# The kernel's tail: which queue loads the rows of the small expert tiles, and how the last sequence is normalised and stored

A Trainium2 kernel in raw Bass, reviewed for correctness before it was run.

## The reference

~~~python
import numpy as np
import jax
import jax.numpy as jnp
def _softmax(x, axis=-1):
    return jax.nn.softmax(x, axis=axis)
def _gelu(x):
    return jax.nn.gelu(x, approximate=True)
def _silu(x):
    return jax.nn.silu(x)
def _sigmoid(x):
    return jax.nn.sigmoid(x)
def _layernorm(x, axis=-1, eps=1e-05):
    m = jnp.mean(x, axis=axis, keepdims=True)
    v = jnp.var(x, axis=axis, keepdims=True)
    return (x - m) / jnp.sqrt(v + eps)
def _scatter_add(tgt, idx, src, axis=0):
    return tgt.at[idx].add(src)
def _segment_sum(src, seg, n):
    return jax.ops.segment_sum(src, seg, n)
kernel_name = 'mk_seq_postln_d1_jaxref_r8_889007'
def setup_inputs(seed: int=0):
    np.random.seed(seed)
    _w = jnp.asarray
    def _L0_attn_setup():
        import jax, jax.numpy as jnp
        import numpy as np
        D_MODEL = 128
        N_HEADS = 16
        LAMBDA = 0.5
        EPS = 1e-09
        key = jax.random.key(seed)
        ks = jax.random.split(key, 5)
        B, L, D = (2, 256, D_MODEL)
        scale = 1.0 / np.sqrt(D)
        return {'x': jax.random.normal(ks[0], (B, L, D), dtype=jnp.float32), 'Wq': jax.random.normal(ks[1], (D, D), dtype=jnp.float32) * scale, 'bq': jnp.zeros((D,), dtype=jnp.float32), 'Wk': jax.random.normal(ks[2], (D, D), dtype=jnp.float32) * scale, 'bk': jnp.zeros((D,), dtype=jnp.float32), 'Wv': jax.random.normal(ks[3], (D, D), dtype=jnp.float32) * scale, 'bv': jnp.zeros((D,), dtype=jnp.float32), 'Wo': jax.random.normal(ks[4], (D, D), dtype=jnp.float32) * scale, 'bo': jnp.zeros((D,), dtype=jnp.float32)}
    _L0_attn_in = _L0_attn_setup()
    def _L0_ffn_setup():
        import jax, jax.numpy as jnp
        import numpy as np
        JITTER_EPS = 0.01
        def phi_routing(logits, jitter_eps=JITTER_EPS):
            m, sel = jax.lax.top_k(logits, 2)
            T, E = logits.shape
            m1 = m[:, :1]
            factor1 = jnp.maximum(jnp.abs(logits), m1)
            mask1 = (m1 - logits) / factor1 > 2.0 * jitter_eps
            p1 = jax.nn.softmax(jnp.where(mask1, -jnp.inf, logits), axis=-1)
            mult1 = jnp.take_along_axis(p1, sel[:, :1], axis=-1)
            m2 = m[:, 1:2]
            factor2 = jnp.maximum(jnp.abs(logits), m2)
            mask2 = (m2 - logits) / factor2 > 2.0 * jitter_eps
            drop_top1 = jnp.arange(E)[None, :] == sel[:, :1]
            p2 = jax.nn.softmax(jnp.where(mask2 | drop_top1, -jnp.inf, logits), axis=-1)
            mult2 = jnp.take_along_axis(p2, sel[:, 1:2], axis=-1)
            return (jnp.concatenate([mult1, mult2], axis=-1), sel)
        key = jax.random.key(seed)
        k = jax.random.split(key, 5)
        B, S, H, F, E = (1, 64, 128, 512, 8)
        return {'hidden_states': jax.random.normal(k[0], (B, S, H), jnp.float32), 'gate_w': jax.random.normal(k[1], (E, H), jnp.float32) * 0.02, 'w1': jax.random.normal(k[2], (E, F, H), jnp.float32) * 0.02, 'w2': jax.random.normal(k[3], (E, H, F), jnp.float32) * 0.02, 'w3': jax.random.normal(k[4], (E, F, H), jnp.float32) * 0.02}
    _L0_ffn_in = _L0_ffn_setup()
    _d = {'L0_attn_x': _L0_attn_in['x'], 'L0_attn_Wq': _L0_attn_in['Wq'], 'L0_attn_bq': _L0_attn_in['bq'], 'L0_attn_Wk': _L0_attn_in['Wk'], 'L0_attn_bk': _L0_attn_in['bk'], 'L0_attn_Wv': _L0_attn_in['Wv'], 'L0_attn_bv': _L0_attn_in['bv'], 'L0_attn_Wo': _L0_attn_in['Wo'], 'L0_attn_bo': _L0_attn_in['bo'], 'L0_ffn_gate_w': _L0_ffn_in['gate_w'], 'L0_ffn_w1': _L0_ffn_in['w1'], 'L0_ffn_w2': _L0_ffn_in['w2'], 'L0_ffn_w3': _L0_ffn_in['w3']}
    _x0 = _d['L0_attn_x']
    _d['L0_attn_x'] = jax.random.normal(jax.random.fold_in(jax.random.key(seed), 1), (16, 512, 128), dtype=_x0.dtype)
    del _x0
    return _d
def reference(L0_attn_x, L0_attn_Wq, L0_attn_bq, L0_attn_Wk, L0_attn_bk, L0_attn_Wv, L0_attn_bv, L0_attn_Wo, L0_attn_bo, L0_ffn_gate_w, L0_ffn_w1, L0_ffn_w2, L0_ffn_w3):
    def _L0_attn_ref(x, Wq, bq, Wk, bk, Wv, bv, Wo, bo):
        import jax, jax.numpy as jnp
        import numpy as np
        D_MODEL = 128
        N_HEADS = 16
        LAMBDA = 0.5
        EPS = 1e-09
        B, L, D = x.shape
        H = N_HEADS
        dk = D // H
        def heads(y):
            return y.reshape(B, L, H, dk).transpose(0, 2, 1, 3)
        Q = heads(x @ Wq.T + bq)
        K = heads(x @ Wk.T + bk)
        V = heads(x @ Wv.T + bv)
        scores = jnp.einsum('bhqd,bhkd->bhqk', Q, K) / jnp.sqrt(jnp.float32(dk))
        probs = jax.nn.softmax(scores, axis=-1)
        intervened = probs.at[:, :, :, 0].set(0.0)
        denom = jnp.clip(intervened.sum(axis=-1, keepdims=True), 1e-09, None)
        intervened = intervened / denom
        combined = probs + LAMBDA * (intervened - probs)
        attn_out = jnp.einsum('bhqk,bhkd->bhqd', combined, V)
        attn_out = attn_out.transpose(0, 2, 1, 3).reshape(B, L, D)
        return attn_out @ Wo.T + bo
    def _L0_ffn_ref(hidden_states, gate_w, w1, w2, w3):
        import jax, jax.numpy as jnp
        import numpy as np
        JITTER_EPS = 0.01
        def phi_routing(logits, jitter_eps=JITTER_EPS):
            m, sel = jax.lax.top_k(logits, 2)
            T, E = logits.shape
            m1 = m[:, :1]
            factor1 = jnp.maximum(jnp.abs(logits), m1)
            mask1 = (m1 - logits) / factor1 > 2.0 * jitter_eps
            p1 = jax.nn.softmax(jnp.where(mask1, -jnp.inf, logits), axis=-1)
            mult1 = jnp.take_along_axis(p1, sel[:, :1], axis=-1)
            m2 = m[:, 1:2]
            factor2 = jnp.maximum(jnp.abs(logits), m2)
            mask2 = (m2 - logits) / factor2 > 2.0 * jitter_eps
            drop_top1 = jnp.arange(E)[None, :] == sel[:, :1]
            p2 = jax.nn.softmax(jnp.where(mask2 | drop_top1, -jnp.inf, logits), axis=-1)
            mult2 = jnp.take_along_axis(p2, sel[:, 1:2], axis=-1)
            return (jnp.concatenate([mult1, mult2], axis=-1), sel)
        B, S, H = hidden_states.shape
        E = w1.shape[0]
        x = hidden_states.reshape(-1, H)
        logits = x @ gate_w.T
        routing_weights, selected = phi_routing(logits)
        T = x.shape[0]
        wte = jnp.zeros((T, E), x.dtype).at[jnp.arange(T)[:, None], selected].add(routing_weights)
        out = jnp.zeros_like(x)
        for e in range(E):
            h = jax.nn.silu(x @ w1[e].T) * (x @ w3[e].T)
            out = out + wte[:, e:e + 1] * (h @ w2[e].T)
        return out.reshape(B, S, H)
    x = L0_attn_x
    x = _layernorm(x + _L0_attn_ref(x, L0_attn_Wq, L0_attn_bq, L0_attn_Wk, L0_attn_bk, L0_attn_Wv, L0_attn_bv, L0_attn_Wo, L0_attn_bo), axis=-1)
    x = _layernorm(x + _L0_ffn_ref(x, L0_ffn_gate_w, L0_ffn_w1, L0_ffn_w2, L0_ffn_w3), axis=-1)
    return x
_drawn_inputs = setup_inputs
def setup_inputs(seed=0):
    import zlib
    import numpy as np
    out = dict(_drawn_inputs(seed))
    spreads = {'L0_attn_bq': (0.0, 0.756),
     'L0_attn_bk': (0.0, 0.8),
     'L0_attn_bv': (0.0, 0.1),
     'L0_attn_bo': (0.0, 0.1)}
    factors = {'L0_ffn_gate_w': 3.968, 'L0_ffn_w1': 3.481, 'L0_ffn_w2': 3.463, 'L0_ffn_w3': 3.464}
    for name, (base, spread) in spreads.items():
        noise = np.random.default_rng([zlib.crc32(name.encode()), seed]).standard_normal(out[name].shape)
        drawn = base * np.exp(spread * noise) if base else spread * noise
        out[name] = jnp.asarray(drawn.astype(out[name].dtype))
    for name, factor in factors.items():
        out[name] = (out[name] * factor).astype(out[name].dtype)
    return out
~~~

## The kernel before

This version passed the check below.

Parts that the change does not touch are left out, as marked.

~~~python
from contextlib import ExitStack
import numpy as np
import concourse.bass as bass
from concourse import mybir
P = 128
NB, L, D = 16, 512, 128
NH = 16
DK = D // NH
NT = NB * L
QC = L // P
HG = 4
NG = NH // HG
VW = 32
PARTS = 3
KR = PARTS * PARTS * DK
KPLANES = 2 * PARTS
MB = 3
MR = 2
E, F = 8, 512
FC = F // P
HALVES = 2
TK = HALVES * P
REGION = NT + TK
FULL = 2 * NT // TK - (E - 1)
TILES = FULL + (2 * NT - FULL * TK) // P + E - 1
ROUTED = NB - 3
FIRST = 2 * ROUTED * L // TK - (E - 1)
ROW = 132
SKIP = 1 << 20
IDLE = 24
WARMING = (16, 96)
EPS = 1e-5
JITTER2 = 0.02
SCALE = float(1.0 / np.sqrt(np.float32(DK)))
BIG = 3.0e38
def layer(nc, xT, x, wqT, wkT, wvT, woT, bq, bk, bv, bo, gateT, w1T, w3T, w2T, out):
    f32, bf16, i32 = mybir.dt.float32, mybir.dt.bfloat16, mybir.dt.int32
    ALU, ACT, AXX = mybir.AluOpType, mybir.ActivationFunctionType, mybir.AxisListType.X
    q_parts_d = nc.dram_tensor("q_parts_d", [2, PARTS, DK, NH * L], bf16).ap()
    k_parts_d = nc.dram_tensor("k_parts_d", [2, KPLANES, DK, NH * L], bf16).ap()
    y_d = nc.dram_tensor("y_d", [2 * NT, D], f32).ap()
    rows_d = nc.dram_tensor("rows_d", [E * REGION + E * TK, ROW], f32).ap()
# ... lines 43 to 46 left out
    with ctx:
        def sb(name, shape, dt=f32):
            return ctx.enter_context(nc.sbuf_tensor(name + "_sb", shape, dt))
        def sem(name):
            return ctx.enter_context(nc.semaphore(name))
        regions = [sb(f"region{n}", [P, E * F]) for n in range(4)]
        QS = [regions[n][:, :].bitcast(bf16).rearrange("p (h q) -> p h q", h=NH) for n in (0, 1)]
        KS = [regions[n][:, :].bitcast(bf16).rearrange("p (h q) -> p h q", h=NH) for n in (2, 3)]
        W1, W3, W2 = regions[0], regions[2], regions[1]
        pt_flat = [sb(f"probs{n}", [P, HG * QC * L]) for n in range(2)]
        PT = [t[:, :].rearrange("p (j c q) -> p j c q", j=HG, c=QC) for t in pt_flat]
# ... lines 58 to 72 left out
        QM, KM = ([t[:, n, :] for n in range(MB)] for t in maxima_sb)
        full = [sb(f"full_{n}", [P, L]) for n in "qk"]
        qk_parts = [sb(f"{n}_parts", [P, PARTS, L], bf16) for n in "qk"]
        VE = [sb(f"values{n}", [P, QC, NH, VW]) for n in range(2)]
# ... lines 77 to 81 left out
        TN = sb("TN", [P, NG, L // VW, VW])
# ... lines 83 to 91 left out
        LL = sb("logits", [P, 2, QC, E])
# ... lines 93 to 97 left out
        H = sb("H", [P, 2, QC, E])
# ... lines 99 to 111 left out
        XE = [sb(f"sent{n}", [P, QC, 2, ROW]) for n in range(2)]
# ... lines 113 to 126 left out
        def psum(name, banks):
            return ctx.enter_context(nc.psum_tensor(name, [P, banks, L], f32))
# ... lines 129 to 133 left out
        RING, YRING = 6, 3
        values_flat = VE[0][:, :, :, :].rearrange("p c h v -> p (c h v)")
        XG = [values_flat[:, n * HALVES * ROW:(n + 1) * HALVES * ROW].rearrange("p (w r) -> p w r", w=HALVES)
              for n in range(RING)]
        parts_flat = [t[:, :, :].rearrange("p t q -> p (t q)").bitcast(f32) for t in qk_parts]
        XGT = [parts_flat[1][:, n * TK:(n + 1) * TK] for n in range(2)]
        XB = [QM[0].bitcast(f32), QM[1].bitcast(f32),
              values_flat[:, RING * HALVES * ROW:RING * HALVES * ROW + TK], parts_flat[1][:, 2 * TK:3 * TK]]
        BRING = len(XB)
        at = 0
        SG = [carve(0, at + n * FC * TK, FC * TK).rearrange("p (c q) -> p c q", c=FC) for n in range(2)]
        at += 2 * FC * TK
        HH = [carve(0, at + n * FC * TK, FC * TK).rearrange("p (c q) -> p c q", c=FC) for n in range(2)]
        at += 2 * FC * TK
        YO = [carve(0, at + n * TK, TK).rearrange("p (w d) -> p w d", w=HALVES) for n in range(YRING)]
# ... lines 149 to 154 left out
        FRING, RRING, FSTATS = 8, 7, 4
# ... lines 156 to 158 left out
        RES = [regions[3][:, n * L:(n + 1) * L].rearrange("p (c d) -> p c d", c=QC) for n in range(RRING)]
# ... lines 160 to 164 left out
        f_vareps, f_negmean, f_rstd, f_shift = (statistics(8 + n, 1).rearrange("p (n c) -> p n c", n=FSTATS)
                                                for n in range(4))
        sum_ps = [mx_ps[:, n, :] for n in range(4)] + [t[:, 0, :] for t in ring_ps]
        SUMS_HELD = len(sum_ps)
        s_weights_qk, s_weights_qk_last = sem("weights_qk"), 16 * 2
# ... lines 170 to 181 left out
        s_maxima_in, MAXIMA_LOADS = [sem(f"maxima_operands_loaded{n}") for n in range(MB)], 16 * 2 * 2
        s_v_step = sem("values_without_key0")
        s_mx_ready, s_mx_done = sem("mx_ready"), sem("mx_done")
        s_m_split, s_m_split_step = sem("m_split"), sem("m_split_step")
        s_m_loaded = [sem(f"m_loaded{n}") for n in range(2)]
        s_ring_ready, s_ring_done = sem("ring_ready"), sem("ring_done")
        s_pv_ready, s_acc_drained = sem("pv_ready"), sem("acc_drained")
        s_norm, s_at = sem("norm_step"), sem("attn_transposed")
        s_xb, s_ysum = sem("x_plus_bo"), sem("residual_sum")
        s_ln, s_rstd = sem("ln_step"), sem("rstd_done")
        s_rt, s_expd, s_offs = sem("route_step"), sem("expd_done"), sem("offsets_step")
        s_chosen = sem("chosen_halves_added")
        s_place, s_places = sem("place_added"), sem("places_by_choice")
        s_sent_step, s_scattered = sem("sent_x"), sem("scattered")
        s_tab, s_tab_done = sem("table_step"), sem("table_done")
        s_ends, s_pad = sem("expert_ends"), sem("padding_stored")
        s_w13, s_w2 = sem("expert_weights_in"), sem("expert_weights_out")
        s_xg = [sem(f"xg_loaded{n}") for n in range(RING)]
        s_xb_in = [sem(f"row_blocks_loaded{n}") for n in range(BRING)]
        s_turned = sem("rows_turned")
        s_up, s_lin, s_silu, s_h = sem("up_ready"), sem("lin_ready"), sem("silu_done"), sem("h_done")
        s_w_copied = sem("tile_weights_copied")
        s_y_ready, s_y = sem("y_ready"), sem("y_drained")
        s_y_out = [sem(f"y_scattered{n}") for n in range(YRING)]
        s_f_in = [sem(f"final_loaded{n}") for n in range(FRING)]
        s_f_step, s_f_rstd, s_f_sum = sem("final_step"), sem("final_rstd"), sem("final_sum")
        s_f_norm = sem("final_norm")
        s_f_stored = [sem(f"final_stored{n}") for n in range(RRING)]
        s_f_vareps = sem("final_vareps")
        UNITS, STEPS = NB * NG, 2 * QC
        PERIODS = range(-2, NB * NG)
        def is_unit(u):
            return 0 <= u < UNITS
        def is_seq(b):
            return 0 <= b < NB
        BEHIND = {(0, 3): ("k1", 2), (1, 3): ("v0", 1), (1, 5): ("v1", 1), (1, 7): ("px", -2),
                  (2, 5): ("wo0", -1), (2, 7): ("wo1", -1), (3, 3): ("q0", 3), (3, 5): ("q1", 3), (3, 7): ("k0", 3)}
        BEFORE = (("q0", 0), ("q1", 0), ("k0", 0), ("k1", 0))
        ONCE = {(-2, 1): ("gc", 0), (-2, 2): ("gw", 0), (-2, 3): ("v0", 0), (-2, 4): ("v1", 0), (-2, 5): ("q0", 1),
                (-2, 6): ("q1", 1), (-2, 7): ("k0", 1), (-1, 0): ("k1", 1)}
        ROUTE = {(0, 0): range(0, 3), (0, 2): range(3, 6), (0, 4): range(6, 9), (1, 0): range(9, 10), (1, 4): range(10, 12),
                 (2, 0): range(12, 14), (2, 4): range(14, 16), (3, 4): range(16, 17)}
        ring_at, ring_count = {}, 0
        for what in BEFORE:
            ring_at[what] = ring_count
            ring_count += 1
        for p in PERIODS:
            for k in range(STEPS):
# ... lines 230 to 244 left out
        TAIL_RING = {(1, 1): ("px", NB - 2), (5, 0): ("wo0", NB - 1), (5, 1): ("wo1", NB - 1),
                     (15, 1): ("px", NB - 1)}
        TAIL = ring_count
# ... lines 248 to 267 left out
        def score_keys(b, g):
            first = k_parts_d[b % 2, 1:1 + PARTS, :, HG * g * L:HG * (g + 1) * L]
            return bass.AP(first.tensor, first.offset, [[NH * L, PARTS * DK], [DK * NH * L, PARTS], [1, HG * L]])
        def maxima_rows(t, u, r):
            return t[u % MB][r:P:2, :]
        def maxima_queries(u):
            b, g = divmod(u, NG)
            first = q_parts_d[b % 2, 0:2, :, HG * g * L:HG * (g + 1) * L]
            return bass.AP(first.tensor, first.offset, [[L, HG], [NH * L, 2 * DK], [1, L]])
        def maxima_keys(u, r):
            b, g = divmod(u, NG)
            first = k_parts_d[b % 2, r:r + 2, :, HG * g * L:HG * (g + 1) * L]
            return bass.AP(first.tensor, first.offset, [[L, HG], [NH * L, 2 * DK], [1, L]])
        def split_no(b, which):
            return 2 * (b - 1) + which
        def split_done(b, which):
            return (s_first_split, 8 - which) if b == 0 else (s_split, split_no(b, which) + 1)
        def halves(t):
            return HALVES if t < FULL else 1
        def rows_in(t):
            return s_xg[t % RING], 16 * (t // RING + 1)
        def blocks_in(t):
            return s_xb_in[t % BRING], 16 * (P // VW) * (t // BRING + 1)
        def blocks(t):
            return XB[t % BRING][:, 0:P * halves(t)]
        def rows_out(t):
            return s_y_out[t % YRING], 16 * sum(halves(n) for n in range(t % YRING, t + 1, YRING))
        def is_tile(t):
            return 0 <= t < TILES
        SPARE, SENT = 16, 16 * 2 * QC
        NORM, LN, RSTD, RT, SENT_STEPS, OFFS = 8, QC, 9, 17, QC + 3, QC + 1
        block = ctx.enter_context(nc.Block())
        @block.sync
        def _(sp):
            def load_xT(b):
                if is_seq(b - 2):
                    sp.wait_ge(s_ring_ready, ring_at["v1", b - 2] + 1)
                sp.dma_start(xT_sb[b % 2][:, :], xT[:, b * L:(b + 1) * L]).then_inc(s_xT[b % 2], 16)
            load_xT(0)
# ... lines 307 to 332 left out
            def load_maxima(u):
                b, g = divmod(u, NG)
                if g == 0:
                    for which in range(2):
                        sp.wait_ge(*(stored(b, which) if b > 0 else first_stored(which)))
                if u >= MB:
                    sp.wait_ge(s_mx_ready, QC * (u - MB + 1))
# ... lines 340 to 410 left out
            def pad_end(e):
                sp.wait_ge(s_ends, 1)
                end = sp.value_load(end_i[0:1, e:e + 1], min_val=0, max_val=E * REGION - TK)
                sp.dma_start(rows_d[bass.ds(end, P), :], padrow[:, :]).then_inc(s_pad, 16)
            load_x(NB - 1)
            sp.wait_ge(s_scattered, SPARE + SENT * ROUTED)
# ... lines 417 to 419 left out
            def first_row(t):
                return sp.value_load(row0_i[0:1, t:t + 1], min_val=0, max_val=E * REGION + (E - 1) * TK)
            def load_blocks(t, row):
                if t >= BRING:
                    sp.wait_ge(s_turned, t - BRING + 1)
                elif t == BRING - 1:
                    sp.wait_ge(*stored(NB - 1, 1))
                for i in range(P // VW):
                    sp.dma_start(blocks(t)[VW * i:VW * (i + 1), :].rearrange("s (j r) -> s j r", r=VW),
                                 rows_d[bass.ds(row, P * halves(t)), VW * i:VW * (i + 1)].rearrange("(j s) r -> s j r", s=VW))\
                      .then_inc(s_xb_in[t % BRING], 16)
            def load_rows(t, row):
                if t >= RING:
                    sp.wait_ge(*rows_out(t - RING))
                sp.dma_start(XG[t % RING][:, 0:halves(t), :], rows_d[bass.ds(row, P * halves(t)), :]
                             .rearrange("(w p) r -> p w r", p=P)).then_inc(s_xg[t % RING], 16)
            first_rows = []
            for t in range(TILES + 2):
                if t == 2:
                    load_weights(UNITS - 1, s_w2, (W2, w2T))
                elif RING + 21 <= t < RING + 21 + E:
                    pad_end(t - RING - 21)
                elif t == FIRST:
                    sp.wait_ge(s_scattered, SPARE + SENT * NB)
                    sp.wait_ge(s_pad, 16 * E)
                    sp.wait_ge(s_tab_done, 3)
                if t < TILES:
                    first_rows.append(first_row(t))
                    load_blocks(t, first_rows[t])
                if t >= 2:
                    load_rows(t - 2, first_rows[t - 2])
            for t in range(TILES - YRING, TILES):
                sp.wait_ge(*rows_out(t))
            sp.wait_ge(s_pv_ready, UNITS)
            def final_load(b):
                if b >= FRING:
                    sp.wait_ge(s_f_sum, b - FRING + 1)
                for s, rows in enumerate((Y0, Y1)):
                    sp.dma_start(rows[b % FRING], y_f[s, b]).then_inc(s_f_in[b % FRING], 16)
            def final_store(b):
                sp.wait_ge(s_f_norm, b + 1)
                sp.dma_start(out_f[b], RES[b % RRING]).then_inc(s_f_stored[b % RRING], 16)
            for b in range(FRING):
                final_load(b)
            for b in range(NB + 2):
                if b + FRING < NB:
                    final_load(b + FRING)
                if b >= 2:
                    final_store(b - 2)
            for b in range(NB - RRING, NB):
                sp.wait_ge(s_f_stored[b % RRING], 16 * (b // RRING + 1))
        @block.tensor
        def _(pe):
            def ring_bank(*what):
                n = ring_at[what]
                if n >= 3:
                    pe.wait_ge(s_ring_done, n - 2 if n < TAIL else n)
                return bank_of(n)
            def maxima(u, c):
                n = QC * u + c
                if n >= 1:
                    pe.wait_ge(s_mx_done, n)
                if c == 0:
                    pe.wait_ge(*maxima_in(u))
                q, k = QM[u % MB], KM[u % MB]
                for j in range(HG):
                    rows = slice(VW * j, VW * (j + 1))
                    last = nc.tensor.matmul(mx_ps[:, j, :], q[rows, P * c:P * (c + 1)], k[rows, :], start=True, stop=True)
                last.then_inc(s_mx_ready, 1)
# ... lines 489 to 644 left out
            for n in range(IDLE):
                nc.tensor.matmul(acc_ps[:, 0, :], KS[1][:, 0, 0:P], KS[1][:, 0, :], start=True, stop=True)
            pe.wait_ge(s_y, TILES)
            for b in range(NB):
                pe.wait_ge(s_f_in[b % FRING], 16 * 2 * (b // FRING + 1))
                if b >= SUMS_HELD:
                    pe.wait_ge(s_f_norm, b - SUMS_HELD + 1)
                for n, part in enumerate((Y0, Y1)):
                    last = nc.tensor.matmul(sum_ps[b % SUMS_HELD], ident[:, :], part[b % FRING].rearrange("p c d -> p (c d)"),
# ... lines 654 to 656 left out
        def _(act):
            nc.scalar.dma_start(wq_sb[:, :], wqT).then_inc(s_weights_qk, 16)
            for dst, src in ((bq_sb, bq), (bk_sb, bk)):
                nc.scalar.dma_start(dst[:, :], src).then_inc(s_biases_qk, 16)
            act.wait_ge(s_pool_const, 1)
            nc.scalar.activation(warm[:, :], ones[:, 0:1], ACT.Identity).then_inc(s_warm, 1)
            act.wait_ge(s_biases_qk, 16 * 2)
            def ring_bank(*what):
                act.wait_ge(s_ring_ready, ring_at[what] + 1)
                return bank_of(ring_at[what])
            def exp_chunk(u, i):
                if i == 0 and u >= 2:
                    act.wait_ge(s_pv_ready, u - 1)
                nc.scalar.activation(PT[u % 2][:, i // QC, i % QC, :], ring_bank("st", u, i),
                                     ACT.Exp, scale=SCALE).then_inc(s_ring_done, 1)
            def negmax_rows(u):
                if u >= 2:
                    act.wait_ge(s_m_split, u - 1)
                nc.scalar.activation(negmax[u % 2][:, :], ring_bank("mT", u)[0:HG * QC, 0:P], ACT.Copy)\
                  .then_inc(s_ring_done, 1)
            def behind(name, b):
                if name == "gc":
                    act.wait_ge(s_weights, s_weights_last)
                    nc.scalar.activation(wog_sb[:, 0:D], wo_sb[:, :], ACT.Copy, scale=0.5).then_inc(s_woh, 1)
                bank = ring_bank(name, b)
                if name in ("q0", "q1", "k0", "k1"):
                    which = int(name[0] == "k")
                    if b > 0:
                        act.wait_ge(*split_done(b - 1, which))
                    done = nc.scalar.activation(full[which][:, half(name)], bank[:, 0:L // 2], ACT.Identity,
                                                bias=(bq_sb, bk_sb)[which][:, 0:1])
# ... lines 688 to 693 left out
                elif name in ("v0", "v1"):
                    chunks = slice(QC // 2 * int(name[1:]), QC // 2 * (int(name[1:]) + 1))
                    if b < 2:
                        act.wait_ge(s_cleared, b + 1)
                    if b >= 2:
                        act.wait_ge(s_pv_ready, NG * (b - 1))
                    if b >= 3:
                        act.wait_ge(s_pre, 2 * (b - 2))
                    rows = bank[:, 0:QC // 2 * (D + E)].rearrange("p (c d) -> p c d", c=QC // 2)
                    nc.scalar.activation(xgate[b % 3][:, chunks, :], rows[:, :, D:D + E], ACT.Copy)
                    done = nc.scalar.activation(VE[b % 2][:, chunks, :, DK:2 * DK],
                                                rows[:, :, 0:D].rearrange("p c (h d) -> p c h d", h=NH), ACT.Copy)
                elif name in ("wo0", "wo1"):
                    chunks = slice(QC // 2 * int(name[2:]), QC // 2 * (int(name[2:]) + 1))
                    if b > 0:
                        act.wait_ge(s_ysum, b)
                        act.wait_ge(s_pre, 2 * b)
                    done = nc.scalar.activation(attn_out[:, chunks, :], bank[:, 0:QC // 2 * (D + E)]
                                                .rearrange("p (c d) -> p c d", c=QC // 2), ACT.Copy)
# ... lines 713 to 716 left out
            def magnitudes(b):
                act.wait_ge(s_logits, b + 1)
                if b > 0:
                    act.wait_ge(s_rt, RT * b)
                nc.scalar.activation(mags[:, :, :], LL[:, 0, :, :], ACT.Abs).then_inc(s_mags, 1)
            def routing_exp(b):
                act.wait_ge(s_rt, RT * b + 8)
                nc.scalar.activation(expd[:, :, :, :], dist[:, :, :, :], ACT.Exp, scale=-1.0).then_inc(s_expd, 1)
            def normed_rows(b, c):
                if c == 0:
                    act.wait_ge(s_rstd, RSTD * (b + 1))
                nc.scalar.activation(XE[b % 2][:, c, 0, 0:D], ysum[:, c, :], ACT.Identity, scale=rstd[:, c:c + 1],
                                     bias=shift[:, c:c + 1]).then_inc(s_sent_step, 1)
            def copy_weights(t):
                if t >= 2:
                    act.wait_ge(s_lin, 2 * (t - 1))
                if t == FIRST:
                    act.wait_ge(s_tab_done, 3)
                expert = act.value_load(woff_i[0:1, t:t + 1], min_val=0, max_val=(E - 1) * F)
                for to, held in ((W1T, W1), (W3T, W3)):
                    nc.scalar.activation(to[t % 2], held[:, bass.ds(expert, F)], ACT.Copy, scale=2.0)\
                      .then_inc(s_w_copied, 1)
            for what in BEFORE:
                behind(*what)
            act.wait_ge(*first_stored(0))
            for r in range(2):
                nc.scalar.dma_start(maxima_rows(QM, 0, r), maxima_queries(0)).then_inc(maxima_in(0)[0], 16)
            for p in PERIODS:
                b, g = divmod(p, NG)
                for k in range(STEPS):
# ... lines 747 to 763 left out
                    if (p, k) == (UNITS - 1, 5):
                        act.wait_ge(s_tab_done, 1)
                        act.wait_ge(s_w13, 16 * 2 * NG)
                        act.wait_ge(*split_done(NB - 1, 1))
                        copy_weights(0)
            for t in range(TILES):
                if is_tile(t + 1):
                    copy_weights(t + 1)
                if t == 0:
                    magnitudes(NB - 2)
                    routing_exp(NB - 2)
                act.wait_ge(s_up, t + 1)
                if t == 0:
                    act.wait_ge(s_pv_ready, UNITS - 1)
                n = P * halves(t)
                nc.scalar.activation(SG[t % 2][:, :, 0:n], up_ps[:, :, 0:n], ACT.Silu).then_inc(s_silu, 1)
                if t == 10:
                    magnitudes(NB - 1)
                if t in (2, 16):
                    for c in range(QC):
                        normed_rows(NB - 2 if t == 2 else NB - 1, c)
                if t == 13:
                    routing_exp(NB - 1)
                for place in range(2):
                    if (t, place) in TAIL_RING:
                        behind(*TAIL_RING[t, place])
            for b in range(NB):
                act.wait_ge(s_f_rstd, 3 * (b + 1))
                if b >= RRING:
                    act.wait_ge(s_f_stored[b % RRING], 16 * (b // RRING))
                for c in range(QC):
                    last = nc.scalar.activation(RES[b % RRING][:, c, :], sum_ps[b % SUMS_HELD][:, P * c:P * (c + 1)],
                                                ACT.Identity, scale=f_rstd[:, b % FSTATS, c:c + 1],
                                                bias=f_shift[:, b % FSTATS, c:c + 1])
                last.then_inc(s_f_norm, 1)
        @block.vector
        def _(dve):
            V = nc.vector
            two_ones = float(np.array([0x3F803F80], np.uint32).view(np.float32)[0])
            V.memset(regions[2][64:P, :], two_ones).then_inc(s_ones, 1)
            def lead(which):
                exact, parts, n = full[which], qk_parts[which], 3 * which
                dve.wait_ge(s_ring_done, ring_at[("q1", "k1")[which], 0] + 1)
                V.tensor_copy(parts[:, 0, :], exact[:, :]).then_inc(s_first_split, 1)
                dve.wait_ge(s_first_split, n + 1)
                V.tensor_tensor(exact[:, :], exact[:, :], parts[:, 0, :], ALU.subtract).then_inc(s_first_split, 1)
                dve.wait_ge(s_first_split, n + 2)
                V.tensor_copy(parts[:, 1, :], exact[:, :]).then_inc(s_first_split, 1)
            def rest(which):
                exact, parts = full[which], qk_parts[which]
                dve.wait_ge(s_first_split, 6 + (which == 0))
                V.tensor_tensor(parts[:, 2, :], exact[:, :], parts[:, 1, :], ALU.subtract).then_inc(s_first_split, 1)
            lead(0)
            lead(1)
# ... lines 818 to 833 left out
            SUMS = TN[:, :, :, :].rearrange("p g c v -> p (g c) v")
# ... lines 835 to 981 left out
            LAST_ROUTES = ((UNITS - 2, 4), (UNITS - 1, 4))
# ... lines 983 to 1056 left out
            def turn_rows(t):
# ... lines 1058 to 1060 left out
                if t >= 2:
                    dve.wait_ge(s_lin, 2 * (t - 1))
                V.transpose(XGT[t % 2][:, 0:P * halves(t)], blocks(t)).then_inc(s_turned, 1)
            turn_rows(0)
            for t in range(TILES + 1):
# ... lines 1066 to 1071 left out
                if is_tile(t - 1):
                    dve.wait_ge(*rows_in(t - 1))
                    dve.wait_ge(s_y_ready, t)
                    if t - 1 >= YRING:
                        dve.wait_ge(*rows_out(t - 1 - YRING))
                    for w in range(halves(t - 1)):
                        at = TK * ((t - 1) % 2) + D * w
                        row = XG[(t - 1) % RING][:, w, :]
                        last = V.scalar_tensor_tensor(out=YO[(t - 1) % YRING][:, w, :], in0=y_ps[:, at:at + D],
                                                      scalar=row[:, D + 1:D + 2], in1=row[:, 0:D],
                                                      op0=ALU.mult, op1=ALU.add)
                    last.then_inc(s_y, 1)
                if is_tile(t):
                    dve.wait_ge(s_silu, t + 1)
                    n = P * halves(t)
                    for s in range(2):
                        part = slice(FC // 2 * s, FC // 2 * (s + 1))
                        dve.wait_ge(s_lin, 2 * t + s + 1)
                        V.tensor_tensor(HH[t % 2][:, part, 0:n], lin_ps[:, part, 0:n], SG[t % 2][:, part, 0:n], ALU.mult)\
                         .then_inc(s_h, 1)
            for b in range(NB):
                n = b % FSTATS
                dve.wait_ge(s_f_sum, b + 1)
                if b >= FSTATS:
                    dve.wait_ge(s_f_step, 2 * QC * (b - FSTATS + 1))
                for c in range(QC):
                    V.bn_stats(f_stats[:, n, c, :], sum_ps[b % SUMS_HELD][:, P * c:P * (c + 1)]).then_inc(s_f_step, 1)
                if b >= FSTATS:
                    dve.wait_ge(s_f_rstd, 3 * (b - FSTATS + 1))
                for c in range(QC):
                    dve.wait_ge(s_f_step, 2 * QC * b + c + 1)
                    V.bn_aggr(f_meanvar[:, n, c, :], f_stats[:, n, c, :]).then_inc(s_f_step, 1)
                dve.wait_ge(s_f_step, 2 * QC * (b + 1))
                V.tensor_scalar(f_vareps[:, n, :], f_meanvar[:, n, :, 1], EPS, None, ALU.add)\
                 .then_inc(s_f_vareps, 1)
        @block.gpsimd
        def _(pool):
            G = nc.gpsimd
            step_of = [0]
            def cst(ins):
                step_of[0] += 1
                ins.then_inc(s_pool_const, 1)
                pool.wait_ge(s_pool_const, step_of[0])
            cst(G.memset(ones[:, :], 1.0))
            cst(G.affine_select(out=ident[:, :], in_=ones[:, :], compare_op=ALU.is_equal, fill=0.0, base=0,
                                pattern=[[-1, P]], channel_multiplier=1))
            cst(G.affine_select(out=upper[:, :], in_=ones[:, :], compare_op=ALU.is_gt, fill=0.0, base=0,
                                pattern=[[1, P]], channel_multiplier=-1))
            cst(G.tensor_scalar(centre[:, :], ident[:, :], -1.0 / D, 2.0, ALU.add, ALU.mult))
            cst(G.memset(minushalf[:, :], -0.5))
            cst(G.iota(rev[:, :, :], pattern=[[0, QC], [-1, E]], base=E, channel_multiplier=0,
                       allow_small_or_imprecise_dtypes=True))
            cst(G.iota(eoff[:, :], pattern=[[REGION // 64, E]], base=0, channel_multiplier=0,
                       allow_small_or_imprecise_dtypes=True))
            cst(G.tensor_scalar(eoff[:, :], eoff[:, :], 64.0, None, ALU.mult))
# ... lines 1127 to 1129 left out
            cst(G.iota(dest[:, :, :], pattern=[[NT, 2], [P, QC]], base=0, channel_multiplier=1,
                       allow_small_or_imprecise_dtypes=True))
            cst(G.iota(tile_no[:, :], pattern=[[1, TILES]], base=0, channel_multiplier=0,
                       allow_small_or_imprecise_dtypes=True))
            cst(G.memset(padrow[:, :], 0.0))
# ... lines 1135 to 1161 left out
            def values_with_bias(b):
# ... lines 1163 to 1166 left out
                G.tensor_tensor(VEb[:, :, :, 0:DK], VEb[:, :, :, DK:2 * DK],
                                bv_sb[:, :].rearrange("p (h d) -> p h d", h=NH).unsqueeze(1)
                                           .to_broadcast([P, QC, NH, DK]), ALU.add).then_inc(s_v_step, 1)
            def values_without_key0(b):
                VEb = VE[b % 2]
# ... lines 1172 to 1175 left out
            SUMS = TN[:, :, :, :].rearrange("p g c v -> p (g c) v")
# ... lines 1177 to 1194 left out
            def normalised_sum(b):
# ... lines 1196 to 1198 left out
                G.tensor_tensor(attn[:, :, :, :].rearrange("p c g d -> p g c d"), T1[:, :, :, :], T2[:, :, :, :],
                                ALU.add).then_inc(s_norm, 1)
            def add_bo(b):
                pool.wait_ge(s_x, 16 * (b + 1))
                if b == 0:
                    pool.wait_ge(s_weights, s_weights_last)
                G.tensor_tensor(x_sb[:, :, :], x_sb[:, :, :],
                                bo_sb[:, :].unsqueeze(1).to_broadcast([P, QC, D]), ALU.add).then_inc(s_xb, 1)
            def residual(b):
                pool.wait_ge(s_ring_done, ring_at["wo1", b] + 1)
# ... lines 1209 to 1213 left out
                if b > 0:
                    pool.wait_ge(s_sent_step, SENT_STEPS * b)
                G.tensor_tensor(ysum[:, :, :], attn_out[:, :, 0:D], x_sb[:, :, :], ALU.add).then_inc(s_ysum, 1)
            def inverse_deviation(b):
                pool.wait_ge(s_ln, LN * (b + 1))
# ... lines 1219 to 1222 left out
                n = RSTD * b
                G.tensor_tensor(twice_mean[:, :], stats[:, :, 1], stats[:, :, 4], ALU.add).then_inc(s_rstd, 1)
                G.tensor_tensor(twice_var[:, :], stats[:, :, 2], stats[:, :, 5], ALU.add).then_inc(s_rstd, 1)
                G.tensor_tensor(apart[:, :], stats[:, :, 1], stats[:, :, 4], ALU.subtract).then_inc(s_rstd, 1)
                pool.wait_ge(s_rstd, n + 3)
                G.tensor_scalar(twice_var[:, :], twice_var[:, :], 4.0 / D, 4.0 * EPS, ALU.mult, ALU.add).then_inc(s_rstd, 1)
                G.tensor_tensor(apart2[:, :], apart[:, :], apart[:, :], ALU.mult).then_inc(s_rstd, 1)
                pool.wait_ge(s_rstd, n + 5)
                G.tensor_tensor(rstd[:, :], twice_var[:, :], apart2[:, :], ALU.add).then_inc(s_rstd, 1)
                pool.wait_ge(s_rstd, n + 6)
                pool.wait_ge(s_pre, 2 * b + 1)
                G.tensor_tensor(pregate[:, :, :], pregate[:, :, :],
                                bog_sb[:, :].unsqueeze(1).to_broadcast([P, QC, E]), ALU.add).then_inc(s_pre, 1)
                G.tensor_tensor(rstd[:, :], rstd[:, :], minushalf[:, :], ALU.pow).then_inc(s_rstd, 1)
                pool.wait_ge(s_rstd, n + 7)
# ... lines 1238 to 1246 left out
            def finish_sent(b):
# ... lines 1248 to 1252 left out
                pool.wait_ge(s_sent_step, SENT_STEPS * b + QC + 2)
                G.tensor_scalar(dest[:, :, :], dest[:, :, :], float(L), None, ALU.add).then_inc(s_sent_step, 1)
            def count_rows(b):
                pool.wait_ge(s_ring_done, ring_at["px", b] + 1)
                if b == ROUTED + 1:
                    pool.wait_ge(s_tab_done, 1)
                if b > 0:
                    pool.wait_ge(s_offs, OFFS * b)
                G.tensor_copy(offs[:, 0, :], offs[:, QC, :] if b > 0 else eoff[:, :]).then_inc(s_offs, 1)
                for c in range(QC):
                    pool.wait_ge(s_offs, OFFS * b + 1 + c)
                    G.tensor_tensor(offs[:, c + 1, :], offs[:, c, :], prefix[:, 1, c, :], ALU.add).then_inc(s_offs, 1)
                pool.wait_ge(s_offs, OFFS * (b + 1))
                G.tensor_tensor(place[:, :, :], prefix[:, 0, :, :], offs[:, 0:QC, :], ALU.add).then_inc(s_place, 1)
                pool.wait_ge(s_place, b + 1)
                pool.wait_ge(s_rt, RT * b + 11)
                G.tensor_tensor(placed[:, :, :, :], H[:, :, :, :], place[:, :, :].unsqueeze(1).to_broadcast([P, 2, QC, E]),
                                ALU.mult).then_inc(s_places, 1)
            def chosen(b):
                pool.wait_ge(s_rt, RT * b + 11)
                G.tensor_tensor(Hs[:, :, :], H[:, 0, :, :], H[:, 1, :, :], ALU.add).then_inc(s_chosen, 1)
            def scatter(b, s, chunks=range(QC)):
                pool.wait_ge(s_rt, RT * (b + 1))
# ... lines 1276 to 1382 left out
            def tail(t):
                b = NB - 1
                if t in (0, 12):
                    chosen(NB - 2 if t == 0 else b)
                if t == 0:
                    add_bo(b)
# ... lines 1389 to 1391 left out
                    normalise_first(b)
                    normalised_sum(b)
                elif t == 2:
                    count_rows(b - 1)
                elif t == 4:
                    finish_sent(b - 1)
                elif t == 5:
                    residual(b)
                elif t == 7:
                    inverse_deviation(b)
                elif t == 17:
                    finish_sent(b)
                elif t == 18:
                    count_rows(b)
                elif 20 <= t < 20 + 2 * QC:
                    scatter(b, *chunk(t - 20))
                if 6 <= t < 6 + 2 * QC:
                    scatter(b - 1, *chunk(t - 6))
            for t in range(TILES):
                tail(t)
                pool.wait_ge(s_y, t + 1)
                for w in range(halves(t)):
                    G.indirect_dma_start(y_d, bass.IndirectOffsetOnAxis(
                        ap=XG[t % RING][:, w, D:D + 1].bitcast(i32), axis=0), YO[t % YRING][:, w, :], None,
                        bounds_check=2 * NT - 1, oob_is_err=False).then_inc(s_y_out[t % YRING], 16)
            for b in range(NB):
                n = b % FSTATS
                pool.wait_ge(s_f_step, 2 * QC * (b + 1))
                if b >= FSTATS:
                    pool.wait_ge(s_f_norm, b - FSTATS + 1)
                G.tensor_scalar(f_negmean[:, n, :], f_meanvar[:, n, :, 0], -1.0, None, ALU.mult).then_inc(s_f_rstd, 1)
                pool.wait_ge(s_f_vareps, b + 1)
                G.tensor_tensor(f_rstd[:, n, :], f_vareps[:, n, :], minushalf[:, :], ALU.pow).then_inc(s_f_rstd, 1)
                pool.wait_ge(s_f_rstd, 3 * b + 2)
                G.tensor_tensor(f_shift[:, n, :], f_negmean[:, n, :], f_rstd[:, n, :], ALU.mult).then_inc(s_f_rstd, 1)
_SHAPES = {
    "xT": (D, NT), "x": (NT, D), "wqT": (D, D), "wkT": (D, D), "wvT": (D, D), "woT": (D, D),
    "bq": (D, 1), "bk": (D, 1), "bv": (1, D), "bo": (1, D), "gateT": (D, E),
    "w1T": (D, E * F), "w3T": (D, E * F), "w2T": (P, E * F),
}
def kernel(**inputs):
# ... lines 1433 to 1451 left out
    args = [nc.dram_tensor(k, list(_SHAPES[k]), mybir.dt.float32, kind="ExternalInput").ap() for k in _SHAPES]
    out = nc.dram_tensor("out", [NT, D], mybir.dt.float32, kind="ExternalOutput").ap()
# ... lines 1454 to 1457 left out
~~~

## The change

The change shortens the end of the kernel. Row loads for the half-size expert tiles (t >= FULL) move from the sync queue to the Pool queue. Pool already issues the scatter whose completion frees the slot, and each slot gets a second semaphore for these loads. For the last sequence, ScalarE normalises the first two 128-row chunks and stores them from its own queue, while VectorE normalises the other two and the sync queue stores them, so the final normalisation and store run in parallel.

~~~diff
--- before.py
+++ after.py
@@ -196,8 +196,9 @@
         s_tab, s_tab_done = sem("table_step"), sem("table_done")
         s_ends, s_pad = sem("expert_ends"), sem("padding_stored")
         s_w13, s_w2 = sem("expert_weights_in"), sem("expert_weights_out")
         s_xg = [sem(f"xg_loaded{n}") for n in range(RING)]
+        s_xg_small = [sem(f"small_xg_loaded{n}") for n in range(RING)]
         s_xb_in = [sem(f"row_blocks_loaded{n}") for n in range(BRING)]
         s_turned = sem("rows_turned")
         s_up, s_lin, s_silu, s_h = sem("up_ready"), sem("lin_ready"), sem("silu_done"), sem("h_done")
         s_w_copied = sem("tile_weights_copied")
@@ -207,8 +208,9 @@
         s_f_step, s_f_rstd, s_f_sum = sem("final_step"), sem("final_rstd"), sem("final_sum")
         s_f_norm = sem("final_norm")
         s_f_stored = [sem(f"final_stored{n}") for n in range(RRING)]
         s_f_vareps = sem("final_vareps")
+        s_f_last = sem("last_half_normed")
         UNITS, STEPS = NB * NG, 2 * QC
         PERIODS = range(-2, NB * NG)
         def is_unit(u):
             return 0 <= u < UNITS
@@ -284,8 +286,10 @@
             return (s_first_split, 8 - which) if b == 0 else (s_split, split_no(b, which) + 1)
         def halves(t):
             return HALVES if t < FULL else 1
         def rows_in(t):
+            if t >= FULL:
+                return s_xg_small[t % RING], 16 * ((t - FULL) // RING + 1)
             return s_xg[t % RING], 16 * (t // RING + 1)
         def blocks_in(t):
             return s_xb_in[t % BRING], 16 * (P // VW) * (t // BRING + 1)
         def blocks(t):
@@ -445,9 +449,9 @@
                     sp.wait_ge(s_tab_done, 3)
                 if t < TILES:
                     first_rows.append(first_row(t))
                     load_blocks(t, first_rows[t])
-                if t >= 2:
+                if 2 <= t < FULL + 2:
                     load_rows(t - 2, first_rows[t - 2])
             for t in range(TILES - YRING, TILES):
                 sp.wait_ge(*rows_out(t))
             sp.wait_ge(s_pv_ready, UNITS)
@@ -456,19 +460,24 @@
                     sp.wait_ge(s_f_sum, b - FRING + 1)
                 for s, rows in enumerate((Y0, Y1)):
                     sp.dma_start(rows[b % FRING], y_f[s, b]).then_inc(s_f_in[b % FRING], 16)
             def final_store(b):
-                sp.wait_ge(s_f_norm, b + 1)
-                sp.dma_start(out_f[b], RES[b % RRING]).then_inc(s_f_stored[b % RRING], 16)
+                if b < NB - 1:
+                    sp.wait_ge(s_f_norm, b + 1)
+                    sp.dma_start(out_f[b], RES[b % RRING]).then_inc(s_f_stored[b % RRING], 16)
+                else:
+                    sp.wait_ge(s_f_last, 1)
+                    sp.dma_start(out_f[b, :, QC // 2:QC, :], RES[b % RRING][:, QC // 2:QC, :])\
+                      .then_inc(s_f_stored[b % RRING], 16)
             for b in range(FRING):
                 final_load(b)
             for b in range(NB + 2):
                 if b + FRING < NB:
                     final_load(b + FRING)
                 if b >= 2:
                     final_store(b - 2)
             for b in range(NB - RRING, NB):
-                sp.wait_ge(s_f_stored[b % RRING], 16 * (b // RRING + 1))
+                sp.wait_ge(s_f_stored[b % RRING], 16 * (b // RRING + (2 if b == NB - 1 else 1)))
         @block.tensor
         def _(pe):
             def ring_bank(*what):
                 n = ring_at[what]
@@ -790,13 +799,17 @@
             for b in range(NB):
                 act.wait_ge(s_f_rstd, 3 * (b + 1))
                 if b >= RRING:
                     act.wait_ge(s_f_stored[b % RRING], 16 * (b // RRING))
-                for c in range(QC):
+                for c in range(QC if b < NB - 1 else QC // 2):
                     last = nc.scalar.activation(RES[b % RRING][:, c, :], sum_ps[b % SUMS_HELD][:, P * c:P * (c + 1)],
                                                 ACT.Identity, scale=f_rstd[:, b % FSTATS, c:c + 1],
                                                 bias=f_shift[:, b % FSTATS, c:c + 1])
                 last.then_inc(s_f_norm, 1)
+            act.wait_ge(s_f_norm, NB)
+            nc.scalar.dma_start(out_f[NB - 1, :, 0:QC // 2, :], RES[(NB - 1) % RRING][:, 0:QC // 2, :])\
+              .then_inc(s_f_stored[(NB - 1) % RRING], 16)
+            act.wait_ge(s_f_stored[(NB - 1) % RRING], 16 * ((NB - 1) // RRING + 2))
         @block.vector
         def _(dve):
             V = nc.vector
             two_ones = float(np.array([0x3F803F80], np.uint32).view(np.float32)[0])
@@ -1103,8 +1116,15 @@
                     V.bn_aggr(f_meanvar[:, n, c, :], f_stats[:, n, c, :]).then_inc(s_f_step, 1)
                 dve.wait_ge(s_f_step, 2 * QC * (b + 1))
                 V.tensor_scalar(f_vareps[:, n, :], f_meanvar[:, n, :, 1], EPS, None, ALU.add)\
                  .then_inc(s_f_vareps, 1)
+            b = NB - 1
+            dve.wait_ge(s_f_rstd, 3 * NB)
+            dve.wait_ge(s_f_stored[b % RRING], 16 * (b // RRING))
+            for c in range(QC // 2, QC):
+                last = V.tensor_scalar(RES[b % RRING][:, c, :], sum_ps[b % SUMS_HELD][:, P * c:P * (c + 1)],
+                                       f_rstd[:, b % FSTATS, c:c + 1], f_shift[:, b % FSTATS, c:c + 1], ALU.mult, ALU.add)
+            last.then_inc(s_f_last, 1)
         @block.gpsimd
         def _(pool):
             G = nc.gpsimd
             step_of = [0]
@@ -1406,10 +1426,17 @@
                 elif 20 <= t < 20 + 2 * QC:
                     scatter(b, *chunk(t - 20))
                 if 6 <= t < 6 + 2 * QC:
                     scatter(b - 1, *chunk(t - 6))
+            def load_rows(t):
+                pool.wait_ge(*rows_out(t - RING))
+                row = pool.value_load(row0_i[0:1, t:t + 1], min_val=0, max_val=E * REGION + (E - 1) * TK)
+                G.dma_start(XG[t % RING][:, 0:halves(t), :], rows_d[bass.ds(row, P * halves(t)), :]
+                            .rearrange("(w p) r -> p w r", p=P)).then_inc(s_xg_small[t % RING], 16)
             for t in range(TILES):
                 tail(t)
+                if FULL <= t + 3 < TILES:
+                    load_rows(t + 3)
                 pool.wait_ge(s_y, t + 1)
                 for w in range(halves(t)):
                     G.indirect_dma_start(y_d, bass.IndirectOffsetOnAxis(
                         ap=XG[t % RING][:, w, D:D + 1].bitcast(i32), axis=0), YO[t % YRING][:, w, :], None,
~~~

## The check

The check is the build for the chip, then a run in the instruction-level simulator with its race detector on. The run must end, and the outputs must be finite and agree with the reference within bounds. The ways it can end:

A. it passes
B. a data race: two accesses to the same memory (SBUF, PSUM or DRAM) that nothing orders, a PSUM bank conflict among them
C. a semaphore race: a wait that different increments can meet, or an increment or clear that is not ordered with a wait and can change what the wait sees
D. deadlock or hang: instructions wait on each other for ever, whether the build finds the cycle, the simulator stops, or the run times out
E. NaN or inf turns up in an output or on the way
F. wrong values: finite, but they differ from the reference by more than the check allows
G. a read of memory that was never written or still holds another tile's data, or an access out of bounds
H. the build refuses the kernel: no space, an operand or instruction that the hardware rules do not allow, or a check of the builder such as low-precision accumulation
I. the chip stops the program with an error

## The review, before the run

Constants: FULL = 57, TILES = 78, FIRST = 45, RING = 6, YRING = 3, RRING = 7, FSTATS = 4.

**Small-tile loads, coverage and counts.** Sync now loads rows while `2 <= t < FULL + 2`, which is tiles 0 to 56. Pool loads when `FULL <= t + 3 < TILES`, so t = 54 to 74 gives tiles 57 to 77. None is missed or loaded twice. For `s_xg_small[3]`, tiles 57, 63, 69 and 75 give waits of 16, 32, 48 and 64. For slot 2, tiles 62, 68 and 74 give 16, 32 and 48. `16 * ((t - FULL) // RING + 1)` is right for every slot.

**Slot reuse.** Pool's `load_rows(t + 3)` waits on `rows_out(t - 3)`. That scatter was issued three trips earlier on the same engine, so the wait cannot deadlock. Its completion covers the scatter's index read from XG. It also covers the VectorE read, through `pool.wait_ge(s_y, t + 1)`.

**rows_d and row0_i.** Pool does not itself wait on `s_pad`, on the full `s_scattered` count or on `s_tab_done` >= 3 before these loads. The order is transitive. At trip 54 Pool has seen `s_y` >= 54, so VectorE has consumed tile 53. Sync issued that tile's load at its trip 55, after the three waits at `t == FIRST`. Safe. The row bound is the one sync already uses, and 128 rows from it stay inside `rows_d`.

**Last store, counts.** Block 15 uses RES[1] and `s_f_stored[1]`. Blocks 1 and 8 bring it to 32, and the two half stores bring it to 64. Sync waits for 16 * (2 + 2) = 64 and ScalarE waits for the same. The two half stores are unordered with each other, but no wait asks for 48. Each half store is issued only after its producer has seen 32, so neither can satisfy a wait for 32 early.

**RES[1] reuse.** VectorE waits for `s_f_stored[b % RRING]` >= 32 before it writes chunks 2 and 3. ScalarE writes chunks 0 and 1. The bytes are disjoint, and each store waits on its own producer (`s_f_last` or `s_f_norm`).

**Statistics.** `f_rstd` and `f_shift` slot 3 is final at `s_f_rstd` = 48, and both engines wait for that. The arithmetic is the same x * rstd + shift. No cycle appears: Pool's last pass needs `s_f_norm` >= 12, and PE needs at most 9.

**PSUM bank of the last sum: least trust.** `sum_ps` lists one-bank slices: four of `mx_ps`, then the ring banks. With four mx banks, three ring banks and one accumulator, SUMS_HELD is 7 and block 15 lands on `mx_ps[:, 1, :]`. Whatever the modulus, both engines use the same entry. ScalarE reads columns 0 to 255 through `sum_ps[b % SUMS_HELD][:, P * c:P * (c + 1)]` for c = 0 and 1. VectorE reads columns 256 to 511 for c = 2 and 3, over all 128 partitions.

Both are released by the same event, `s_f_rstd` = 48, and by an `s_f_stored[1]` >= 32 met long before. Nothing makes either wait for the other: VectorE does not wait on `s_f_norm` = 16, and ScalarE does not wait on `s_f_last`. Each side issues two instructions of a few hundred nanoseconds, so overlap is close to certain.

The Trainium skill's "PSUM — Partial Sum Buffer" page says two engines may not access one bank and 32-partition quadrant at once. It includes a ScalarE read against a VectorE read on disjoint columns, and says the hardware raises a collision and mostly returns wrong data. Before the change ScalarE alone read this bank at that point, after VectorE's `bn_stats` and through the semaphore chain.

No byte is both read and written here, so a purely byte-level detector would stay silent. One that guards PSUM by bank would report it.

**Build.** `pool.value_load` with a dynamic DRAM offset mirrors sync's use. `tensor_scalar` with two fp32 [P, 1] scalars and one PSUM input is legal. Seven more semaphores should fit. The four-index slice of `out_f` relies on a definition that is not shown.

Chances: A 0.38, B 0.50, C 0.04, D 0.02, E 0.01, F 0.01, G 0.01, H 0.02, I 0.01.

Forecast: B.

## The result

The version failed with a data race.

~~~text
PsumBankConflict: PSUM bank conflict (core 0): DVE READ(mx_ps) and the earlier Activation READ(mx_ps) both use PSUM bank 1, partitions 0-31, and nothing orders them: the earlier instruction is Activation instruction #1666 and engine DVE is only synchronized with Activation instructions through #1653. Two engines may not access one 2048-byte PSUM bank within the same 32-partition quadrant at the same time, reads included and whether or not their bytes overlap (here partitions 0-127 on Activation and 0-127 on DVE): the bank is one single-ported RAM per partition and the hardware does not arbitrate. On trn2 the NEFF runs to completion and NRT reports TRAINIUM_NC_ERROR_TYPE_PSUM_COLLISION (NRT_EXEC_COMPLETED_WITH_ERR, code 1004), a colliding read can return corrupted data and a colliding Activation or DVE write is mostly dropped; measured for every pairing of a PE write, an Activation read or write and a DVE read or write in one block, clean across quadrants and across banks. Order the two with a semaphore wait, or put them on different banks. (neuron-cc's scheduler fences such pairs, in a pass concourse does not run; Tile serializes the accesses to each PSUM bank.)
Prior Instruction I-18536 : ACT Activation wait:S[final_stored1]>=32 out=[dt.float32@region3_sb_set+512:[[4096, 128], [1, 128]]] in=[dt.float32@mx_ps_set+512:[[2048, 128], [1, 128]], dt.float32@region3_sb_set+3772:[[4096, 128], [1, 1]], dt.float32@region3_sb_set+3756:[[4096, 128], [1, 1]], 0] func=ActivationFunctionType.Identity 
Current Instruction I-21536 : DVE TensorScalarPtr wait:S[final_stored1]>=32 out=[dt.float32@region3_sb_set+768:[[4096, 128], [1, 128]]] in=[dt.float32@mx_ps_set+768:[[2048, 128], [1, 128]], dt.float32@region3_sb_set+3758:[[4096, 128], [1, 1]], dt.float32@region3_sb_set+3774:[[4096, 128], [1, 1]]] op0=AluOpType.mult reverse0=False op1=AluOpType.add reverse1=False apply_transpose=False is_tensor_scalar_addr=False is_scalar_tensor_tensor=False is_tensor_tensor_scan=False negate_second_output=False 
~~~

## The repair

A later version passed the same check. Against the failing version:

~~~diff
--- before.py
+++ after.py
@@ -203,19 +203,19 @@
         s_up, s_lin, s_silu, s_h = sem("up_ready"), sem("lin_ready"), sem("silu_done"), sem("h_done")
         s_w_copied = sem("tile_weights_copied")
         s_y_ready, s_y = sem("y_ready"), sem("y_drained")
         s_y_out = [sem(f"y_scattered{n}") for n in range(YRING)]
         s_f_in = [sem(f"final_loaded{n}") for n in range(FRING)]
         s_f_step, s_f_rstd, s_f_sum = sem("final_step"), sem("final_rstd"), sem("final_sum")
         s_f_norm = sem("final_norm")
         s_f_stored = [sem(f"final_stored{n}") for n in range(RRING)]
         s_f_vareps = sem("final_vareps")
-        s_f_last = sem("last_half_normed")
+        s_f_half = sem("last_half_normed")
         UNITS, STEPS = NB * NG, 2 * QC
         PERIODS = range(-2, NB * NG)
         def is_unit(u):
             return 0 <= u < UNITS
         def is_seq(b):
             return 0 <= b < NB
         BEHIND = {(0, 3): ("k1", 2), (1, 3): ("v0", 1), (1, 5): ("v1", 1), (1, 7): ("px", -2),
                   (2, 5): ("wo0", -1), (2, 7): ("wo1", -1), (3, 3): ("q0", 3), (3, 5): ("q1", 3), (3, 7): ("k0", 3)}
         BEFORE = (("q0", 0), ("q1", 0), ("k0", 0), ("k1", 0))
@@ -459,21 +459,23 @@
                 if b >= FRING:
                     sp.wait_ge(s_f_sum, b - FRING + 1)
                 for s, rows in enumerate((Y0, Y1)):
                     sp.dma_start(rows[b % FRING], y_f[s, b]).then_inc(s_f_in[b % FRING], 16)
             def final_store(b):
                 if b < NB - 1:
                     sp.wait_ge(s_f_norm, b + 1)
                     sp.dma_start(out_f[b], RES[b % RRING]).then_inc(s_f_stored[b % RRING], 16)
                 else:
-                    sp.wait_ge(s_f_last, 1)
-                    sp.dma_start(out_f[b, :, QC // 2:QC, :], RES[b % RRING][:, QC // 2:QC, :])\
-                      .then_inc(s_f_stored[b % RRING], 16)
+                    for s in range(2):
+                        part = slice(QC // 2 * s, QC // 2 * (s + 1))
+                        sp.wait_ge(*((s_f_half, 1) if s == 0 else (s_f_norm, NB)))
+                        sp.dma_start(out_f[b, :, part, :], RES[b % RRING][:, part, :])\
+                          .then_inc(s_f_stored[b % RRING], 16)
             for b in range(FRING):
                 final_load(b)
             for b in range(NB + 2):
                 if b + FRING < NB:
                     final_load(b + FRING)
                 if b >= 2:
                     final_store(b - 2)
             for b in range(NB - RRING, NB):
                 sp.wait_ge(s_f_stored[b % RRING], 16 * (b // RRING + (2 if b == NB - 1 else 1)))
@@ -794,27 +796,25 @@
                 if t == 13:
                     routing_exp(NB - 1)
                 for place in range(2):
                     if (t, place) in TAIL_RING:
                         behind(*TAIL_RING[t, place])
             for b in range(NB):
                 act.wait_ge(s_f_rstd, 3 * (b + 1))
                 if b >= RRING:
                     act.wait_ge(s_f_stored[b % RRING], 16 * (b // RRING))
-                for c in range(QC if b < NB - 1 else QC // 2):
+                for c in range(QC):
                     last = nc.scalar.activation(RES[b % RRING][:, c, :], sum_ps[b % SUMS_HELD][:, P * c:P * (c + 1)],
                                                 ACT.Identity, scale=f_rstd[:, b % FSTATS, c:c + 1],
                                                 bias=f_shift[:, b % FSTATS, c:c + 1])
+                    if (b, c) == (NB - 1, 1):
+                        last.then_inc(s_f_half, 1)
                 last.then_inc(s_f_norm, 1)
-            act.wait_ge(s_f_norm, NB)
-            nc.scalar.dma_start(out_f[NB - 1, :, 0:QC // 2, :], RES[(NB - 1) % RRING][:, 0:QC // 2, :])\
-              .then_inc(s_f_stored[(NB - 1) % RRING], 16)
-            act.wait_ge(s_f_stored[(NB - 1) % RRING], 16 * ((NB - 1) // RRING + 2))
         @block.vector
         def _(dve):
             V = nc.vector
             two_ones = float(np.array([0x3F803F80], np.uint32).view(np.float32)[0])
             V.memset(regions[2][64:P, :], two_ones).then_inc(s_ones, 1)
             def lead(which):
                 exact, parts, n = full[which], qk_parts[which], 3 * which
                 dve.wait_ge(s_ring_done, ring_at[("q1", "k1")[which], 0] + 1)
                 V.tensor_copy(parts[:, 0, :], exact[:, :]).then_inc(s_first_split, 1)
@@ -1111,25 +1111,18 @@
                     V.bn_stats(f_stats[:, n, c, :], sum_ps[b % SUMS_HELD][:, P * c:P * (c + 1)]).then_inc(s_f_step, 1)
                 if b >= FSTATS:
                     dve.wait_ge(s_f_rstd, 3 * (b - FSTATS + 1))
                 for c in range(QC):
                     dve.wait_ge(s_f_step, 2 * QC * b + c + 1)
                     V.bn_aggr(f_meanvar[:, n, c, :], f_stats[:, n, c, :]).then_inc(s_f_step, 1)
                 dve.wait_ge(s_f_step, 2 * QC * (b + 1))
                 V.tensor_scalar(f_vareps[:, n, :], f_meanvar[:, n, :, 1], EPS, None, ALU.add)\
                  .then_inc(s_f_vareps, 1)
-            b = NB - 1
-            dve.wait_ge(s_f_rstd, 3 * NB)
-            dve.wait_ge(s_f_stored[b % RRING], 16 * (b // RRING))
-            for c in range(QC // 2, QC):
-                last = V.tensor_scalar(RES[b % RRING][:, c, :], sum_ps[b % SUMS_HELD][:, P * c:P * (c + 1)],
-                                       f_rstd[:, b % FSTATS, c:c + 1], f_shift[:, b % FSTATS, c:c + 1], ALU.mult, ALU.add)
-            last.then_inc(s_f_last, 1)
         @block.gpsimd
         def _(pool):
             G = nc.gpsimd
             step_of = [0]
             def cst(ins):
                 step_of[0] += 1
                 ins.then_inc(s_pool_const, 1)
                 pool.wait_ge(s_pool_const, step_of[0])
             cst(G.memset(ones[:, :], 1.0))
~~~

## Which parts matter

Each of these was run through the same check:

- only the part of the repair at lines 803 to 803 (from `for c in range(QC if b < NB - 1 else QC // 2):`) of the failing version: failed with a data race, as before
- only the part of the repair at lines 1120 to 1126 (from `b = NB - 1`) of the failing version: deadlocked ("DeadlockException: Deadlock detected! / simulate(): machine quiescent with 5 timeline(s) still parked — deadlock: /   core 0 I-25071: parked on SemWait { wait: SyncWait { sync_type: semaphore, id: 204, ant_name: Some("final_stored1"), wait_mode: sem_ge_imm, wait_value: Some(64), wait_reg: None }, receive_overhead_ns: 4 }")
- the repair without its part at lines 803 to 803 (from `for c in range(QC if b < NB - 1 else QC // 2):`) of the failing version: was refused by the build ("AssertionError: I-18539: 2 semaphore updates (last_half_normed, final_norm) on one instruction; bass accepts 1. The compiler would reject final_norm. Put final_norm on a later instruction. /   line 1474, in kernel: layer(nc, *args, out) /   line 667, in layer: @block.scalar")
- the repair without its part at lines 807 to 811 (from `last.then_inc(s_f_norm, 1)`) of the failing version: deadlocked ("DeadlockException: Deadlock detected! / simulate(): machine quiescent with 5 timeline(s) still parked — deadlock: /   core 0 I-25075: parked on SemWait { wait: SyncWait { sync_type: semaphore, id: 204, ant_name: Some("final_stored1"), wait_mode: sem_ge_imm, wait_value: Some(64), wait_reg: None }, receive_overhead_ns: 4 }")

## Why

**The fault.** For the last sequence the change splits one normalisation between two engines. ScalarE runs `for c in range(QC if b < NB - 1 else QC // 2):`, which is chunks 0 and 1. VectorE runs `for c in range(QC // 2, QC):`, which is chunks 2 and 3. Both take their input from `sum_ps[b % SUMS_HELD]` with b = 15, one 2 KiB bank, over all 128 partitions. The columns differ, but the bank and the quadrants do not.

**The message.** Both instructions wait for `S[final_stored1]>=32`, which is 16 * (15 // 7). The Activation reads `mx_ps_set+512`, chunk 0 of bank 1. The VectorE instruction reads `mx_ps_set+768`, which is 256 columns further on: chunk 2.

What VectorE knows of ScalarE also counts out. Its `dve.wait_ge(s_f_rstd, 3 * NB)` depends on Pool's pass for b = 15. That pass had waited for `s_f_norm` >= 15 - 4 + 1 = 12, the last activation of b = 11. Blocks 12, 13 and 14 add 12 activations, and chunk 0 of block 15 is the 13th. The message gives #1653 and #1666, also 13 apart, if each number is one activation. The other wait, `s_f_stored[1]` >= 32, reaches only the store of block 8. Nothing orders VectorE behind ScalarE's reads of block 15, or the reverse.

**What cures it.** Removing the VectorE block at lines 1120 to 1126 removes the second reader. That part alone no longer reported a race, but it deadlocked. In code order, sync reaches `sp.wait_ge(s_f_last, 1)` in `final_store` before its closing waits, and the only increment of `s_f_last` was in the removed block. ScalarE first issues its half store, taking `s_f_stored[1]` from 32 to 48, and then waits for 64. The missing 16 belong to sync's store behind the stuck wait. The printed line shows only the wait for 64; the engines are read from the code.

The other lines carry the removed work:

- Line 803 gives all four chunks back to ScalarE. Alone it still races, since VectorE still reads the bank. Left out of the repair, chunk 1 becomes the last activation and carries both `s_f_half` and `s_f_norm`, which the build refuses.
- The part at 807 to 811 adds the `s_f_half` increment and removes ScalarE's store and waits. Left out, sync waits for an `s_f_half` that nothing raises, `s_f_stored[1]` stops at 48, and ScalarE waits for 64.
- The new `final_store` issues both halves from sync, so 32 + 16 + 16 still meets the wait for 64.

This is a cure: ScalarE alone reads the bank for the last normalisation, and it follows VectorE's `bn_stats` through `s_f_step` and `s_f_rstd`. It gives up the parallel normalisation. Renaming `s_f_last` to `s_f_half` changes nothing by itself. The Pool row loads and `s_xg_small` stand unchanged in the passing version, so they have no part in the fault.

**Not settled.** The message shows missing order, not that the two reads overlapped in simulated time. Keeping the split and adding `dve.wait_ge(s_f_norm, NB)` before VectorE's reads should order them, at the cost of the overlap (not run).

## On a chip

It can do harm on trn2. The Trainium skill's "PSUM — Partial Sum Buffer" page reports that a ScalarE read and a VectorE read that overlap in one bank and quadrant, even on disjoint columns, raise `PSUM_COLLISION` (status 1004) and mostly return wrong data. Whether these two pairs of reads overlap on a given run is not shown, and ScalarE may still be busy with earlier blocks when VectorE starts; but both wait on the same `s_f_rstd` and `s_f_stored[1]` values, and nothing keeps the reads apart.

## The review in hindsight

The review was right, and it named the very pair in the message. The deciding step was to treat the bank as the unit rather than the bytes: "Whatever the modulus, both engines use the same entry." It then checked that neither engine waits for the other: "VectorE does not wait on `s_f_norm` = 16, and ScalarE does not wait on `s_f_last`."

It derived SUMS_HELD = 7 and `mx_ps[:, 1, :]` from a bank count that it stated as a condition, and the tool's bank 1 and offset +512 agree. It also had the number behind the tool's limit, "Pool's last pass needs `s_f_norm` >= 12", but used it only to rule out a cycle. Counting on from there, that chain leaves ScalarE's blocks 12 to 15 unordered with VectorE's last reads, which would have backed the missing order with a count.

It left 0.38 on a pass, in doubt whether the detector works by bytes or by banks. "Overlap is close to certain" rests on an estimate of durations that no run shows.

## What to carry to other kernels

When work on one PSUM tile is split between ScalarE and VectorE, check the bank and the 32-partition quadrant, not the columns: two reads of disjoint columns of one bank and quadrant still conflict. Find a semaphore chain from one engine's last access to the other's first; two waits on the same earlier event order neither against the other. When undoing such a split, follow every semaphore that the removed instructions raised, since two partial repairs here deadlocked and one put two updates on one instruction.
